# Separate arrival semaphore for the batch-1 input prefetch, with the matching Vector-engine wait

A Trainium2 kernel in raw Bass, reviewed for correctness before it was run.

## The reference

~~~python
import numpy as np
import jax
import jax.numpy as jnp
def _softmax(x, axis=-1):
    return jax.nn.softmax(x, axis=axis)
def _gelu(x):
    return jax.nn.gelu(x, approximate=True)
def _silu(x):
    return jax.nn.silu(x)
def _sigmoid(x):
    return jax.nn.sigmoid(x)
def _layernorm(x, axis=-1, eps=1e-05):
    m = jnp.mean(x, axis=axis, keepdims=True)
    v = jnp.var(x, axis=axis, keepdims=True)
    return (x - m) / jnp.sqrt(v + eps)
def _scatter_add(tgt, idx, src, axis=0):
    return tgt.at[idx].add(src)
def _segment_sum(src, seg, n):
    return jax.ops.segment_sum(src, seg, n)
kernel_name = 'mk_adj_resnorm_d4_adj_r2_0249e4'
def setup_inputs(seed: int=0):
    np.random.seed(seed)
    _w = jnp.asarray
    def _rec_inputs():
        import jax
        import jax.numpy as jnp
        _gk = jax.random.key(seed)
        x = 7.22e-05 + 1 * jax.random.normal(jax.random.fold_in(_gk, 1), (8, 1024, 128), jnp.float32)
        _w = (1.0 + jnp.arange(1024, dtype=jnp.float32)) ** (-0.5)
        _w = _w / _w.mean()
        _pij = jnp.clip(0.00390625 * _w[:, None] * _w[None, :], 0.0, 1.0)
        _a = jax.random.uniform(jax.random.fold_in(_gk, 2), (1024, 1024)) < _pij
        _a = jnp.logical_or(_a, jnp.eye(1024, dtype=bool))
        _af = _a.astype(jnp.float32)
        _af = _af * jax.random.uniform(jax.random.fold_in(_gk, 3), (1024, 1024), jnp.float32, 0.05, 1)
        adj = _af
        return (x, adj)
    x, adj = _rec_inputs()
    def _L0_gnn_setup():
        import jax, jax.numpy as jnp
        import numpy as np
        B, N, F_IN, F_OUT = (8, 4096, 128, 128)
        EPS = 1e-12
        key = jax.random.key(seed)
        k1, k2, k3, k4 = jax.random.split(key, 4)
        x = jax.random.normal(k1, (B, N, F_IN), dtype=jnp.float32)
        adj = jax.random.uniform(k2, (N, N), dtype=jnp.float32)
        weight = jax.random.normal(k3, (F_IN, F_OUT), dtype=jnp.float32) * 0.05
        bias = jax.random.normal(k4, (F_OUT,), dtype=jnp.float32) * 0.05
        return {'x': x, 'adj': adj, 'weight': weight, 'bias': bias}
    _L0_gnn_all = _L0_gnn_setup()
    _L0_gnn_in = {k: v for k, v in _L0_gnn_all.items() if k in ('weight', 'bias')}
    del _L0_gnn_all
    def _L1_gnn_setup():
        import jax, jax.numpy as jnp
        import numpy as np
        B, N, D = (4, 4096, 128)
        key = jax.random.key(seed)
        kx, ka, kq, kk, kv = jax.random.split(key, 5)
        x = jax.random.normal(kx, (B, N, D), dtype=jnp.float32)
        mask = (jax.random.uniform(ka, (N, N)) < 0.05).astype(jnp.float32)
        A_shape = jnp.clip(mask + jnp.eye(N, dtype=jnp.float32), 0.0, 1.0)
        q = jax.random.normal(kq, (D, D), dtype=jnp.float32)
        k = jax.random.normal(kk, (D, D), dtype=jnp.float32)
        v = jax.random.normal(kv, (D, D), dtype=jnp.float32)
        return {'x': x, 'A_shape': A_shape, 'q': q, 'k': k, 'v': v}
    _L1_gnn_all = _L1_gnn_setup()
    _L1_gnn_in = {k: v for k, v in _L1_gnn_all.items() if k in ('q', 'k', 'v')}
    del _L1_gnn_all
    def _L2_gnn_setup():
        import jax, jax.numpy as jnp
        import numpy as np
        B, N, D, OUT = (8, 1024, 128, 128)
        key = jax.random.key(seed)
        k1, k2, k3, k4, k5, k6 = jax.random.split(key, 6)
        stdv = 1.0 / np.sqrt(OUT)
        inputs = jax.random.normal(k1, (B, N, D), dtype=jnp.float32)
        relation = jax.random.normal(k2, (N, N), dtype=jnp.float32)
        gl = 1.0 / np.sqrt(2 * D + 1)
        g_w = jax.random.uniform(k3, (2 * D + 1,), minval=-gl, maxval=gl, dtype=jnp.float32)
        g_b = jax.random.uniform(k4, (), minval=-gl, maxval=gl, dtype=jnp.float32)
        weight = jax.random.uniform(k5, (D, OUT), minval=-stdv, maxval=stdv, dtype=jnp.float32)
        bias = jax.random.uniform(k6, (OUT,), minval=-stdv, maxval=stdv, dtype=jnp.float32)
        return {'inputs': inputs, 'relation': relation, 'g_w': g_w, 'g_b': g_b, 'weight': weight, 'bias': bias}
    _L2_gnn_all = _L2_gnn_setup()
    _L2_gnn_in = {k: v for k, v in _L2_gnn_all.items() if k in ('g_w', 'g_b', 'weight', 'bias')}
    del _L2_gnn_all
    def _L3_gnn_setup():
        import jax, jax.numpy as jnp
        import numpy as np
        B, N, CIN, COUT, K = (8192, 17, 128, 128, 3)
        def _cheb_basis(adj):
            n = adj.shape[0]
            d_inv_sqrt = jnp.sum(adj, axis=-1) ** (-0.5)
            eye = jnp.eye(n, dtype=adj.dtype)
            L = eye - d_inv_sqrt[:, None] * adj * d_inv_sqrt[None, :]
            T2 = 2.0 * (L @ L) - eye
            return jnp.stack([eye, L, T2])
        key = jax.random.key(seed)
        kx, ka, kw = jax.random.split(key, 3)
        x = jax.random.normal(kx, (B, N, CIN), dtype=jnp.float32)
        adj = jax.random.uniform(ka, (N, N), dtype=jnp.float32)
        weight = jax.random.normal(kw, (K, 1, CIN, COUT), dtype=jnp.float32) * 0.05
        bias = jnp.zeros((1, 1, COUT), dtype=jnp.float32)
        return {'x': x, 'adj': adj, 'weight': weight, 'bias': bias}
    _L3_gnn_all = _L3_gnn_setup()
    _L3_gnn_in = {k: v for k, v in _L3_gnn_all.items() if k in ('weight', 'bias')}
    del _L3_gnn_all
    return {'x': x, 'adj': adj, 'L0_gnn_weight': _L0_gnn_in['weight'], 'L0_gnn_bias': _L0_gnn_in['bias'], 'L1_gnn_q': _L1_gnn_in['q'], 'L1_gnn_k': _L1_gnn_in['k'], 'L1_gnn_v': _L1_gnn_in['v'], 'L2_gnn_g_w': _L2_gnn_in['g_w'], 'L2_gnn_g_b': _L2_gnn_in['g_b'], 'L2_gnn_weight': _L2_gnn_in['weight'], 'L2_gnn_bias': _L2_gnn_in['bias'], 'L3_gnn_weight': _L3_gnn_in['weight'], 'L3_gnn_bias': _L3_gnn_in['bias']}
def reference(x, adj, L0_gnn_weight, L0_gnn_bias, L1_gnn_q, L1_gnn_k, L1_gnn_v, L2_gnn_g_w, L2_gnn_g_b, L2_gnn_weight, L2_gnn_bias, L3_gnn_weight, L3_gnn_bias):
    import jax
    import jax.numpy as jnp
    def _L0_gnn_ref(x, adj, weight, bias):
        import jax, jax.numpy as jnp
        import numpy as np
        B, N, F_IN, F_OUT = (8, 4096, 128, 128)
        EPS = 1e-12
        y = jnp.einsum('nm,bmf->bnf', adj, x)
        y = y + x
        y = jnp.einsum('bnf,fo->bno', y, weight) + bias
        norm = jnp.sqrt(jnp.sum(y * y, axis=2, keepdims=True))
        y = y / jnp.maximum(norm, EPS)
        return y
    def _L1_gnn_ref(x, A_shape, q, k, v):
        import jax, jax.numpy as jnp
        import numpy as np
        B, N, D = (4, 4096, 128)
        input_dimension = x.shape[-1]
        Q = x @ q
        K = x @ k
        A = jnp.einsum('bnd,bmd->bnm', Q, K)
        A = A / jnp.sqrt(jnp.float32(input_dimension))
        A = jnp.tanh(A / 8.0) * 8.0
        A = jnp.exp(A) * A_shape
        A = A / jnp.sum(A, axis=-1, keepdims=True)
        out = A @ x @ v
        return out
    def _L2_gnn_ref(inputs, relation, g_w, g_b, weight, bias):
        import jax, jax.numpy as jnp
        import numpy as np
        B, N, D, OUT = (8, 1024, 128, 128)
        b, n, d = inputs.shape
        w_j = g_w[:d]
        w_i = g_w[d:2 * d]
        w_r = g_w[2 * d]
        sj = inputs @ w_j
        si = inputs @ w_i
        res = si[:, :, None] + sj[:, None, :] + relation[None] * w_r + g_b
        agg = jnp.einsum('bij,bjd->bid', res, inputs)
        return agg @ weight + bias
    def _L3_gnn_ref(x, adj, weight, bias):
        import jax, jax.numpy as jnp
        import numpy as np
        B, N, CIN, COUT, K = (8192, 17, 128, 128, 3)
        def _cheb_basis(adj):
            n = adj.shape[0]
            d_inv_sqrt = jnp.sum(adj, axis=-1) ** (-0.5)
            eye = jnp.eye(n, dtype=adj.dtype)
            L = eye - d_inv_sqrt[:, None] * adj * d_inv_sqrt[None, :]
            T2 = 2.0 * (L @ L) - eye
            return jnp.stack([eye, L, T2])
        mul_L = _cheb_basis(adj)
        h = jnp.einsum('knm,bmc->kbnc', mul_L, x)
        h = jnp.einsum('kbnc,kcd->kbnd', h, weight[:, 0])
        out = jnp.sum(h, axis=0) + bias
        return jax.nn.relu(out)
    x = _layernorm(x + _L0_gnn_ref(x, adj, L0_gnn_weight, L0_gnn_bias), axis=-1)
    x = _layernorm(x + _L1_gnn_ref(x, adj, L1_gnn_q, L1_gnn_k, L1_gnn_v), axis=-1)
    x = _layernorm(x + _L2_gnn_ref(x, adj, L2_gnn_g_w, L2_gnn_g_b, L2_gnn_weight, L2_gnn_bias), axis=-1)
    x = _layernorm(x + _L3_gnn_ref(x, adj, L3_gnn_weight, L3_gnn_bias), axis=-1)
    return x
_drawn_inputs = setup_inputs
def setup_inputs(seed=0):
    import zlib
    import numpy as np
    out = dict(_drawn_inputs(seed))
    spreads = {'L3_gnn_bias': (0.0, 0.1)}
    factors = {'L2_gnn_bias': 28.066}
    for name, (base, spread) in spreads.items():
        noise = np.random.default_rng([zlib.crc32(name.encode()), seed]).standard_normal(out[name].shape)
        drawn = base * np.exp(spread * noise) if base else spread * noise
        out[name] = jnp.asarray(drawn.astype(out[name].dtype))
    for name, factor in factors.items():
        out[name] = (out[name] * factor).astype(out[name].dtype)
    return out
~~~

## The kernel before

This version failed with a semaphore race:

~~~text
SemaphoreRace: SP (I-68) increments semaphore 104:x_in from 16 to 32 and is not ordered after DVE (I-1392)'s wait for it >= 16, which can be met by SP (I-52) (incremented it to 16) and also by this update: on hardware the wait may pass after either.
~~~

Parts that the change does not touch are left out, as marked.

~~~python
import concourse.bass as bass
from concourse import mybir
from contextlib import ExitStack
import numpy as np
F32 = mybir.dt.float32
F16 = mybir.dt.float16
U32 = mybir.dt.uint32
ALU = mybir.AluOpType
ACT = mybir.ActivationFunctionType
AX = mybir.AxisListType
B, N, D = 8, 1024, 128
P = 128
C = N // P
HALF = 512
EPS = 1e-5
NORM_FLOOR = 1e-12
MIN_MAX = 1e-30
POW2_MASK = 0x7F800000
X_UP = 16.0
SUM_UP = 4096.0
SJ_UP = 1024.0
W_DOWN = 1.0 / 32
R_DOWN = 1.0 / 256
Q_DOWN = 1.0 / 4
ADJ_UP = 256.0
LO_UP = 2048.0
P_UP = 16.0
Y0_DOWN = 1.0 / 1024
Y2_DOWN = 1.0 / 1024
TANH_CAP = 8.0
ROOT, ARG, SHIFT = 5, 6, 7
LN_ARG = (4, 4, 5, 4)
LN_LINKS = (5, 5, 6, 5)
DVE_COPIES = 1
END_PARTS = ((0, 6), (6, 8))
END = 4
L2_LINKS = 4
V_CHUNKS = 5
AVW = 130
RING = 4
AHEAD = 3
class Count:
    def __init__(self, eng, sem, b, per):
        self.eng, self.sem, self.base, self.per, self.n = eng, sem, b * per, per, 0
    def mark(self, ins):
        ins.then_inc(self.sem, 1)
        self.n += 1
    def wait(self):
        self.eng.wait_ge(self.sem, self.base + self.n)
    def link(self, ins):
        self.mark(ins)
        self.wait()
    def end(self):
        assert self.n == self.per, (self.n, self.per)
class Stage:
    def __init__(self, x3, xq, gr, pq, u, outb, acc):
        self.x3, self.xq, self.gr, self.pq, self.u, self.outb, self.acc = x3, xq, gr, pq, u, outb, acc
def adj_resnorm(nc, x, adj, w0, b0, q, k, v, gw, gb, w2, b2, w3, b3, out):
    ctx = ExitStack()
    with ctx:
        def sb(name, shape, dt=F32):
            return ctx.enter_context(nc.sbuf_tensor(name, shape, dt))
        def ps(name, shape):
            return ctx.enter_context(nc.psum_tensor(name, shape, F32))
        def sem(name):
            return ctx.enter_context(nc.semaphore(name))
        adjT = sb("adjT", [P, C, N])
        a_hi = sb("a_hi", [P, C, N], F16)
        a_lo = sb("a_lo", [P, C, N], F16)
        adj_rows = sb("adj_rows", [P, C, N])
        later = adj_rows[:].rearrange("p c n -> p (c n)").bitcast(F16)
        def late(first, size, **dims):
            inner, = dims
            return later[:, first:first + size].rearrange(f"p (a {inner}) -> p a {inner}", **dims)
        ident = sb("ident", [P, P])
        ident_up = sb("ident_up", [P, P], F16)
        ones = sb("ones", [P, P])
        w2_sb = sb("w2_sb", [P, D])
        w0s, ms, vs, w2s = (sb(n_, [P, 2, D], F16) for n_ in ("w0s", "ms", "vs", "w2s"))
        w3s = sb("w3s", [P, 3, 2, D], F16)
        wjp = sb("wjp", [P, 4])
        b0_bc, b2_bc, b3_bc, wj_bc, wi_bc = (sb(n_, [P, D]) for n_ in ("b0_bc", "b2_bc", "b3_bc", "wj_bc", "wi_bc"))
        wr_gb = sb("wr_gb", [P, 2])
        wmax, wpow, winv = (sb(n_, [P, 5]) for n_ in ("wmax", "wpow", "winv"))
        coef = sb("coef", [P, 8])
        c_w0, c_tanh, c_v, c_l2, c_u, c_o = (coef[:, j:j + 1] for j in range(6))
        deg, dis, dis2, root_deg, eps_deg, r_scale, q_scale = (sb(n_, [P, C]) for n_ in ("deg", "dis", "dis2", "root_deg", "eps_deg", "r_scale", "q_scale"))
        b3_rows = sb("b3_rows", [P, C, D])
        x0 = sb("x0", [P, C, D])
        xmax, xpow, xinv, c_y0 = (sb(n_, [P, 1]) for n_ in ("xmax", "xpow", "xinv", "c_y0"))
        x0s = sb("x0s", [P, 2, C, D], F16)
        yT = sb("yT", [P, 2, N], F16)
        x1T = sb("x1T", [P, 2, N], F16)
        xts = (x1T, late(0, 2 * N, n=N))
        gs = (sb("g", [P, 2, N], F16), late(2 * N, 2 * N, n=N))
        rs = late(4 * N, 2 * N, n=N)
        vhis = (sb("vhi", [P, C, AVW], F16), late(6 * N, C * AVW, w=AVW))
        vhss = (sb("vhs", [P, C, AVW], F16), late(6 * N + C * AVW, C * AVW, w=AVW))
        vlos = (sb("vlo", [P, C, D], F16), late(6 * N + 2 * C * AVW, C * D, d=D))
        att = sb("att", [P, RING, N])
        p_hi, p_lo = sb("p_hi", [P, RING, N], F16), sb("p_lo", [P, RING, N], F16)
        xas = (sb("xa", [P, C, D]), sb("xb1", [P, C, D]))
        w0_sb, q_sb, k_sb, v_sb, qT, kT, m_sb = (xas[1][:, j] for j in range(7))
        x2s = sb("x2s", [P, 2, C, D], F16)
        one_sj = sb("one_sj", [P, C, 3], F16)
        sj = sb("sj", [P, C])
        sig = sb("sig", [P, C])
        tmp = sb("tmp", [P, C, D])
        xs = sb("xs", [P, 4])
        xb = sb("xb", [P, 2, P])
        r2b = sb("r2b", [P, D])
        x3 = sb("x3", [P, C, D])
        w3_sb, w3c = x3[:, 0:3], x3[:, 3:6]
        xq = sb("xq", [P, 2, N], F16)
        pq = sb("pq", [P, C, D])
        u = sb("u", [P, C, D])
        outb = sb("outb", [P, C, D])
        stats = sb("stats", [P, 5, C, 2, 3])
        pair = sb("pair", [P, C, 2])
        minus_half = sb("minus_half", [P, C])
        small = sb("small", [P, 5, 8, C])
        rsum, rinv = sb("rsum", [P, 9]), sb("rinv", [P, C])
        junk = att[:].rearrange("p r n -> p (r n)").bitcast(F16)
        r0 = ps("r0", [P, N])
        r1 = ps("r1", [P, N])
        av = ps("av", [P, 3, HALF])
        m7 = ps("m7", [P, HALF])
        r2 = av[:].rearrange("p a n -> p (a n)")[:, 0:N]
        def cd(ap):
            return ap.rearrange("p (c d) -> p c d", c=C)
        z_all = Stage(x3, xq, rs, pq, u, outb, r0)
        z_end = Stage(cd(att[:, 0]), x1T, p_hi[:, 0:2], cd(att[:, 1]), cd(att[:, 2]), cd(att[:, 3]), r1)
        names = ("w_in bc_in wq_in iu_ok x_in ident_ok const_ok qk_t qk_c m_cp m_mm w_max w_sum w_red w_ok wj_c "
                 "tr adj_hi adj_cp adj_cv adj_lo deg_ok sc_ok b3_ok "
                 "norm_r dis_ok x_max x_sum x_st x_hi x_lo "
                 "y0_mm y0_hi y0_lo p0_mm e0_c e0 x1t_mm x1t_hi x1t_lo g_mm g_hi g_lo v_mm v_hi v_s v_lo "
                 "s_mm th ex pm ph pl av_mm e1a e1a_c x2_hi sj_c e1b "
                 "xx_mm xb_c xb_ok y2_mm y2_hi y2_lo rr_mm p2_mm l2_c x3t_mm x3t_hi x3t_lo "
                 "r_mm r_hi r_lo p_mm p_cp u_mm u_ok t_mm q_ok q_hi q_lo o_mm fa f_c stored").split()
        names += [f"ln{k_}{end}" for k_ in range(4) for end in ("", "_r", "_v", "_a")]
        S = {n_: sem(n_) for n_ in names}
        adj_in = [sem(f"adj_in{c}") for c in range(C)]
        block = ctx.enter_context(nc.Block())
        def half(h):
            return slice(h * HALF, (h + 1) * HALF)
        def chunk(c):
            return slice(c * P, (c + 1) * P)
        def half_chunks(h):
            return slice(h * C // 2, (h + 1) * C // 2)
        def is_first(i, n):
            return isinstance(i, int) and i == n
        def x0_of(b):
            return outb if b == 1 else x0
        x_v = x.rearrange("b (c p) d -> b p c d", p=P)
        @block.sync
        def _(sp):
            sp.dma_start(x0[:], x_v[0]).then_inc(S["x_in"], 16)
            adj_v = adj.rearrange("(c p) m -> c p m", p=P)
            for c in range(C):
                sp.dma_start(adj_rows[:, c, :], adj_v[c]).then_inc(adj_in[c], 16)
            for dst, src in ((b0_bc[:], b0), (b2_bc[:], b2), (b3_bc[:], b3.rearrange("a b d -> (a b d)")),
                             (wj_bc[:], gw[0:D]), (wi_bc[:], gw[D:2 * D]),
                             (wr_gb[:, 0:1], gw[2 * D:2 * D + 1]), (wr_gb[:, 1:2], gb)):
                sp.dma_start(dst, src.partition_broadcast(P)).then_inc(S["bc_in"], 16)
            sp.dma_start(x0_of(1)[:], x_v[1]).then_inc(S["x_in"], 16)
            out_v = out.rearrange("b (c p) d -> b p c d", p=P)
            sp.wait_ge(S["e0"], 1)
            sp.dma_start(x0[:], x_v[2]).then_inc(S["x_in"], 16)
            for i in range(2, B):
                if i < B - 1:
                    sp.wait_ge(S["e0"], i + 1)
                    sp.dma_start(x0[:], x_v[i + 1]).then_inc(S["x_in"], 16)
                sp.wait_ge(S["ln3_a"], i - 1)
                sp.dma_start(out_v[i - 2], outb[:]).then_inc(S["stored"], 16)
            sp.wait_ge(S["ln3_a"], B - 1)
            sp.dma_start(out_v[B - 2], outb[:]).then_inc(S["stored"], 16)
            for h, (first, end) in enumerate(END_PARTS):
                sp.wait_ge(S["ln3_v"], h + 1)
                sp.wait_ge(S["ln3_a"], B + h)
                sp.dma_start(out_v[B - 1][:, first:end], z_end.outb[:, first:end]).then_inc(S["stored"], 16)
            sp.wait_ge(S["stored"], 16 * (B + 1))
        @block.gpsimd
        def _(pool):
            nc.gpsimd.memset(ident[:], 0.0).then_inc(S["ident_ok"], 1)
            pool.wait_ge(S["ident_ok"], 1)
            nc.gpsimd.affine_select(out=ident[:], in_=ident[:], compare_op=ALU.not_equal, fill=1.0, base=0,
                                    pattern=[[-1, P]], channel_multiplier=1).then_inc(S["ident_ok"], 1)
            nc.gpsimd.memset(minus_half[:], -0.5).then_inc(S["ident_ok"], 1)
            pool.wait_ge(S["ident_ok"], 3)
            def inverse_root(dst, src):
                return nc.gpsimd.tensor_tensor(dst, src, minus_half[:], ALU.pow)
            def norm_root(k_, b):
                pool.wait_ge(S[f"ln{k_}"], LN_LINKS[k_] * b + LN_ARG[k_])
                inverse_root(small[:, k_, ROOT], small[:, k_, ARG]).then_inc(S[f"ln{k_}_r"], 1)
            def row_root(b):
                pool.wait_ge(S["e0_c"], 8 * (b + 1))
                inverse_root(small[:, 4, ROOT], small[:, 4, ARG]).then_inc(S["norm_r"], 1)
            row_root(0)
            norm_root(0, 0)
            pool.wait_ge(S["deg_ok"], C)
            inverse_root(dis[:], deg[:]).then_inc(S["dis_ok"], 1)
            row_root(1)
            norm_root(0, 1)
            norm_root(1, 0)
            for i in range(1, B - 1):
                norm_root(2, i - 1)
                if i >= 2:
                    norm_root(3, i - 2)
                row_root(i + 1)
                norm_root(0, i + 1)
                norm_root(1, i)
            norm_root(2, B - 2)
            norm_root(3, B - 3)
            norm_root(2, B - 1)
            norm_root(3, B - 2)
            for h, part in enumerate(END_PARTS):
                hc = slice(*part)
                pool.wait_ge(S["ln3"], LN_LINKS[3] * (B - 1) + LN_ARG[3] * (h + 1))
                nc.gpsimd.tensor_tensor(small[:, END, ROOT, hc], small[:, END, ARG, hc], minus_half[:, hc],
                                        ALU.pow).then_inc(S["ln3_r"], 1)
        @block.scalar
        def _(act):
            for dst, src in ((q_sb, q), (k_sb, k)):
                act.dma_start(dst, src).then_inc(S["wq_in"], 16)
            for dst, src in ((w0_sb, w0), (v_sb, v), (w2_sb[:], w2)):
                act.dma_start(dst, src).then_inc(S["w_in"], 16)
            act.dma_start(w3_sb, w3.rearrange("k o c d -> c (k o) d")).then_inc(S["w_in"], 16)
            def copy(dst, src, scale=1.0, **more):
                return nc.scalar.activation(dst, src, ACT.Copy, scale=scale, **more)
            def x0_hi(b):
                act.wait_ge(S["x_st"], 5 * (b + 1))
                copy(x0s[:, 0], x0_of(b)[:], xinv[:]).then_inc(S["x_hi"], 1)
            x0_hi(0)
            for c in range(C):
                act.wait_ge(S["tr"], c + 1)
                src = cd((r0[:], r2)[c % 2])
                copy(a_hi[:, :, chunk(c)], src, ADJ_UP).then_inc(S["adj_hi"], 1)
                if c == C - 1:
                    act.wait_ge(S["adj_lo"], C)
                if c >= DVE_COPIES:
                    copy(adjT[:, :, chunk(c)], src, LO_UP * P_UP).then_inc(S["adj_cp"], 1)
                if c == C - 3:
                    act.wait_ge(S["y0_mm"], 1)
                    copy(yT[:, 0, half(0)], r1[:, half(0)], Y0_DOWN).then_inc(S["y0_hi"], 1)
            def degrees(first, last_):
                for c in range(first, last_):
                    copy(junk[:, c * N:(c + 1) * N], adj_rows[:, c, :], accum_out=deg[:, c:c + 1]).then_inc(S["deg_ok"], 1)
            def bias_rows():
                act.wait_ge(S["bc_in"], 16 * 7)
                act.wait_ge(S["sc_ok"], 1)
                for c in range(C):
                    l_ = copy(b3_rows[:, c], b3_bc[:], root_deg[:, c:c + 1])
                l_.then_inc(S["b3_ok"], 1)
            def norm(k_, b, t, first):
                act.wait_ge(S[f"ln{k_}"], LN_LINKS[k_] * (b + 1))
                for j in range(first, C):
                    l_ = nc.scalar.activation(t[:, j], t[:, j], ACT.Identity, scale=small[:, k_, ROOT, j:j + 1],
                                              bias=small[:, k_, SHIFT, j:j + 1])
                l_.then_inc(S[f"ln{k_}_a"], 1)
            def copy_x2(b):
                act.wait_ge(S["ln1_v"], b + 1)
                act.wait_ge(S["ln1_a"], b + 1)
                if not is_first(b, 0):
                    act.wait_ge(S["y2_mm"], 2 * b)
                copy(x2s[:, 0], xas[b % 2][:], X_UP).then_inc(S["x2_hi"], 1)
            def y2_hi(b, h):
                act.wait_ge(S["y2_mm"], 2 * b + h + 1)
                copy(yT[:, 0, half(h)], r1[:, half(h)] if is_first(b, B - 1) else m7[:], Y2_DOWN).then_inc(S["y2_hi"], 1)
            def x3t_hi(z, b, h):
                act.wait_ge(S["x3t_mm"], 2 * b + h + 1)
                copy(z.xq[:, 0, half(h)], z.acc[:, half(h)], X_UP).then_inc(S["x3t_hi"], 1)
            def r_hi(z, b, h):
                act.wait_ge(S["r_mm"], 2 * b + h + 1)
                for j in range(h * C // 2, (h + 1) * C // 2):
                    l_ = copy(z.gr[:, 0, chunk(j)], r2[:, chunk(j)], r_scale[:, j:j + 1])
# ... lines 276 to 376 left out
                    x3t_hi(z_all, i - 1, h)
                for h in range(2):
                    r_hi(z_all, i - 1, h)
                if last:
                    act.wait_ge(S["q_lo"], 2 * (i - 1))
                p_copy(z_all, i - 1)
                if last:
                    norm(3, i - 2, outb, 0)
                q_hi(z_all, i - 1, 0)
                norm(0, i + 1, xas[(i + 1) % 2], V_CHUNKS)
                x1t_hi(i + 1, r1)
                q_hi(z_all, i - 1, 1)
                norm(1, i, xas[i % 2], V_CHUNKS)
                g_hi(i + 1, r2)
                v_hi(i + 1, r1)
                v_scaled(i + 1)
                copy_x2(i)
            start()
            back(1)
            for i in range(2, B - 1):
                front(i)
                back(i)
            front(B - 1)
            norm(1, B - 1, xas[(B - 1) % 2], V_CHUNKS)
            y2_hi(B - 2, 1)
            copy_x2(B - 1)
            norm(2, B - 2, x3, V_CHUNKS)
            act.wait_ge(S["p2_mm"], B - 1)
            for h in range(2):
                y2_hi(B - 1, h)
            act.wait_ge(S["o_mm"], 2 * (B - 2))
            for h in range(2):
                x3t_hi(z_all, B - 2, h)
            for h in range(2):
                r_hi(z_all, B - 2, h)
            act.wait_ge(S["q_lo"], 2 * (B - 2))
            p_copy(z_all, B - 2)
            norm(3, B - 3, outb, 0)
            norm(2, B - 1, z_end.x3, V_CHUNKS)
            for h in range(2):
                x3t_hi(z_end, B - 1, h)
            q_hi(z_all, B - 2, 0)
            q_hi(z_all, B - 2, 1)
            for h in range(2):
                r_hi(z_end, B - 1, h)
            p_copy(z_end, B - 1)
            for h in range(2):
                q_hi(z_end, B - 1, h)
            norm(3, B - 2, outb, 0)
            for h, (first, end) in enumerate(END_PARTS):
                act.wait_ge(S["ln3"], LN_LINKS[3] * (B - 1) + 2 * LN_ARG[3] + 1 + h)
                for j in range((first + end) // 2, end):
                    l_ = nc.scalar.activation(z_end.outb[:, j], z_end.outb[:, j], ACT.Identity,
                                              scale=small[:, END, ROOT, j:j + 1], bias=small[:, END, SHIFT, j:j + 1])
                l_.then_inc(S["ln3_a"], 1)
        @block.vector
        def _(dve):
            tt = nc.vector.tensor_tensor
            ts = nc.vector.tensor_scalar
            stt = nc.vector.scalar_tensor_tensor
            def row(ap, n=C):
                return ap.unsqueeze(1).to_broadcast([P, n, D])
            def chunk_stats(k_, src, chunks=range(C)):
                for j in chunks:
                    l_ = nc.vector.bn_stats(stats[:, k_, j].rearrange("p a k -> p (a k)"), src[:, j])
                return l_
            def ln_stats(k_, b, src):
                chunk_stats(k_, src).then_inc(S[f"ln{k_}"], 1)
            def ln_arg(k_, b, cs=slice(0, C), at=None, before=0):
                ch = Count(dve, S[f"ln{k_}"], b, LN_ARG[k_])
                ch.base, ch.n = LN_LINKS[k_] * b + before, 1
                ch.wait()
                at = k_ if at is None else at
                st, sm = stats[:, at, cs], small[:, at, :, cs]
                me, mo = st[:, :, 0, 1], st[:, :, 1, 1]
                tt(sm[:, 0], me, mo, ALU.subtract)
                ch.mark(stt(sm[:, 2], st[:, :, 0, 2], 0.0 if k_ == 3 else D * EPS, st[:, :, 1, 2], ALU.add, ALU.add))
                stt(sm[:, 4], me, -1.0, mo, ALU.mult, ALU.subtract)
                ch.wait()
                if k_ == 3:
                    stt(sm[:, 1], sm[:, 0], 0.25, sm[:, 0], ALU.mult, ALU.mult)
                    ch.link(stt(sm[:, 3], sm[:, 2], 1.0 / D, eps_deg[:, cs], ALU.mult, ALU.add))
                    ch.mark(tt(sm[:, ARG], sm[:, 3], sm[:, 1], ALU.add))
                else:
                    ch.link(stt(sm[:, 1], sm[:, 0], 0.25, sm[:, 0], ALU.mult, ALU.mult))
                    if k_ == 2:
                        ch.link(stt(sm[:, 3], sm[:, 2], 1.0 / D, sm[:, 1], ALU.mult, ALU.add))
                        ch.mark(tt(sm[:, ARG], sm[:, 3], dis2[:, cs], ALU.mult))
                    else:
                        ch.mark(stt(sm[:, ARG], sm[:, 2], 1.0 / D, sm[:, 1], ALU.mult, ALU.add))
                ch.end()
            def shift(sm):
                return stt(sm[:, SHIFT], sm[:, 4], 0.5, sm[:, ROOT], ALU.mult, ALU.mult)
            def ln_begin(k_, b, src):
                ln_stats(k_, b, src)
                ln_arg(k_, b)
            def ln_shift(k_, b):
                dve.wait_ge(S[f"ln{k_}_r"], b + 1)
                shift(small[:, k_]).then_inc(S[f"ln{k_}"], 1)
            def ln_norm(k_, b, t):
                dve.wait_ge(S[f"ln{k_}"], LN_LINKS[k_] * (b + 1))
                sm = small[:, k_]
                for j in range(V_CHUNKS):
                    l_ = ts(t[:, j], t[:, j], sm[:, ROOT, j:j + 1], sm[:, SHIFT, j:j + 1], ALU.mult, ALU.add)
                l_.then_inc(S[f"ln{k_}_v"], 1)
            nc.vector.memset(ones[:], 1.0)
            nc.vector.memset(one_sj[:, :, 0:1], 1.0)
            nc.vector.memset(vhis[0][:, :, D:D + 1], 1.0)
            nc.vector.memset(vhss[0][:, :, D:D + 1], 1.0 / LO_UP).then_inc(S["const_ok"], 1)
            def x0_max(b):
                dve.wait_ge(S["x_in"], 16 * (b + 1))
                nc.vector.tensor_reduce(xmax[:], x0_of(b)[:].rearrange("p c d -> p (c d)"), AX.X, ALU.max,
                                        apply_absolute_value=True).then_inc(S["x_max"], 1)
            def x0_scale_read(b):
                dve.wait_ge(S["x_sum"], b + 1)
                ts(xpow[:], m7[:, 4:5], MIN_MAX, None, ALU.max).then_inc(S["x_st"], 1)
            def x0_scales(b):
                ch = Count(dve, S["x_st"], b, 5)
                ch.n = 1
                ch.wait()
                ch.link(ts(xpow[:].bitcast(U32), xpow[:].bitcast(U32), POW2_MASK, None, ALU.bitwise_and))
                ch.link(nc.vector.reciprocal(xinv[:], xpow[:]))
                ch.mark(ts(c_y0[:], xpow[:], 1.0 / SUM_UP, None, ALU.mult))
                ch.mark(ts(xinv[:], xinv[:], SUM_UP, None, ALU.mult))
                ch.end()
            def x0_lo(b):
                dve.wait_ge(S["x_hi"], b + 1)
                stt(x0s[:, 1], x0_of(b)[:], xinv[:], x0s[:, 0], ALU.mult, ALU.subtract).then_inc(S["x_lo"], 1)
            x0_max(0)
            x0_scale_read(0)
            x0_scales(0)
            dve.wait_ge(S["qk_t"], 1)
            nc.vector.tensor_copy(qT, m7[:, 0:P])
            nc.vector.tensor_copy(kT, m7[:, P:2 * P]).then_inc(S["qk_c"], 1)
            x0_lo(0)
            dve.wait_ge(S["m_mm"], 1)
            nc.vector.tensor_copy(m_sb, m7[:, 2 * P:3 * P]).then_inc(S["m_cp"], 1)
            w_ch = Count(dve, S["w_red"], 0, 16)
            def weights_max():
                dve.wait_ge(S["w_in"], 16 * 4)
                tt(w3c[:, 2], w3_sb[:, 0], w3_sb[:, 1], ALU.add)
                nc.vector.tensor_copy(w3c[:, 0], w3_sb[:, 2])
                stt(w3c[:, 1], w3_sb[:, 2], 4.0, w3_sb[:, 1], ALU.mult, ALU.add).then_inc(S["m_cp"], 1)
                dve.wait_ge(S["m_cp"], 2)
                tt(w3c[:, 2], w3c[:, 2], w3_sb[:, 2], ALU.add).then_inc(S["m_cp"], 1)
                dve.wait_ge(S["m_cp"], 3)
                for j, w in enumerate((w0_sb, m_sb, v_sb, w2_sb[:], w3c.rearrange("p k d -> p (k d)"))):
                    nc.vector.tensor_reduce(wmax[:, j:j + 1], w, AX.X, ALU.max,
                                            apply_absolute_value=True).then_inc(S["w_max"], 1)
            def weights_scale():
                dve.wait_ge(S["w_sum"], 1)
                w_ch.link(ts(wpow[:], m7[:, 3 * P:3 * P + 5], MIN_MAX, None, ALU.max))
                w_ch.link(ts(wpow[:].bitcast(U32), wpow[:].bitcast(U32), POW2_MASK, None, ALU.bitwise_and))
                w_ch.link(nc.vector.reciprocal(winv[:], wpow[:]))
                w_ch.link(ts(winv[:], winv[:], SUM_UP, None, ALU.mult))
                xw = X_UP * SUM_UP
                ts(c_w0, wpow[:, 0:1], 1.0 / (ADJ_UP * Y0_DOWN * SUM_UP), None, ALU.mult)
                ts(c_tanh, wpow[:, 1:2], 1.0 / (X_UP * xw * W_DOWN * float(np.sqrt(float(D))) * TANH_CAP), None, ALU.mult)
                ts(c_v, wpow[:, 2:3], 1.0 / (xw * W_DOWN), None, ALU.mult)
                ts(c_u, wpow[:, 4:5], 1.0 / xw, None, ALU.mult)
                ts(c_o, wpow[:, 4:5], 1.0 / (xw * R_DOWN * Q_DOWN * ADJ_UP), None, ALU.mult)
            def weights_split(*which):
                parts = ((w0_sb, w0s[:, 0], w0s[:, 1]), (m_sb, ms[:, 0], ms[:, 1]),
                         (v_sb, vs[:, 0], vs[:, 1]), (w2_sb[:], w2s[:, 0], w2s[:, 1]),
                         (w3c, w3s[:, :, 0], w3s[:, :, 1]))
                for j in which:
                    w, hi, lo = parts[j]
                    w_ch.link(ts(hi, w, winv[:, j:j + 1], None, ALU.mult))
                    w_ch.mark(stt(lo, w, winv[:, j:j + 1], hi, ALU.mult, ALU.subtract))
            def gate_weights():
                ch = Count(dve, S["wj_c"], 0, 6)
                ch.link(nc.vector.tensor_reduce(wjp[:, 0:1], wj_bc[:], AX.X, ALU.add, apply_absolute_value=True))
                ch.link(ts(wjp[:, 1:2], wjp[:, 0:1], MIN_MAX, None, ALU.max))
                ch.link(ts(wjp[:, 1:2].bitcast(U32), wjp[:, 1:2].bitcast(U32), POW2_MASK, None, ALU.bitwise_and))
                ts(wjp[:, 3:4], wjp[:, 1:2], 1.0 / (X_UP * SJ_UP), None, ALU.mult)
                ch.link(nc.vector.reciprocal(wjp[:, 2:3], wjp[:, 1:2]))
                ch.link(ts(wjp[:, 2:3], wjp[:, 2:3], SJ_UP, None, ALU.mult))
                ch.link(ts(wj_bc[:], wj_bc[:], wjp[:, 2:3], None, ALU.mult))
                ch.end()
                w_ch.link(ts(c_l2, wpow[:, 3:4], 1.0 / (X_UP * SUM_UP * ADJ_UP * Y2_DOWN), None, ALU.mult))
                w_ch.mark(ts(c_l2, c_l2, wr_gb[:, 0:1], None, ALU.mult))
            dve.wait_ge(S["ident_ok"], 3)
            ts(ident_up[:], ident[:], ADJ_UP, None, ALU.mult).then_inc(S["iu_ok"], 1)
            for c in range(C):
                src = cd((r0[:], r2)[c % 2])
                if c < DVE_COPIES:
                    dve.wait_ge(S["adj_hi"], c + 1)
                    ts(adjT[:, :, chunk(c)], src, LO_UP * P_UP, None, ALU.mult).then_inc(S["adj_cv"], 1)
                    dve.wait_ge(S["adj_cv"], c + 1)
                if c == C - 1:
                    dve.wait_ge(S["adj_hi"], C)
                    l_ = stt(a_lo[:, :, chunk(c)], src, ADJ_UP, a_hi[:, :, chunk(c)], ALU.mult, ALU.subtract)
                else:
                    if c >= DVE_COPIES:
                        dve.wait_ge(S["adj_cp"], c + 1 - DVE_COPIES)
                    l_ = stt(a_lo[:, :, chunk(c)], adjT[:, :, chunk(c)], ADJ_UP / (LO_UP * P_UP), a_hi[:, :, chunk(c)],
                             ALU.mult, ALU.subtract)
                l_.then_inc(S["adj_lo"], 1)
                if c == 0:
                    weights_max()
                if c == 3:
                    weights_scale()
                    weights_split(0)
                if c == 5:
                    dve.wait_ge(S["y0_hi"], 1)
                    stt(yT[:, 1, half(0)], r1[:, half(0)], Y0_DOWN, yT[:, 0, half(0)], ALU.mult, ALU.subtract).then_inc(S["y0_lo"], 1)
            def row_scales():
                dve.wait_ge(S["dis_ok"], 1)
                tt(dis2[:], dis[:], dis[:], ALU.mult)
                stt(r_scale[:], dis[:], -R_DOWN, dis[:], ALU.mult, ALU.mult)
                stt(q_scale[:], dis[:], -1.0, dis[:], ALU.mult, ALU.mult)
                ts(eps_deg[:], deg[:], EPS, None, ALU.mult)
                nc.vector.memset(vhis[1][:, :, D:D + 1], 1.0)
                nc.vector.memset(vhss[1][:, :, D:D + 1], 1.0 / LO_UP)
                tt(root_deg[:], deg[:], dis[:], ALU.mult).then_inc(S["sc_ok"], 1)
            def split_lo(dst, src, scale, hi, name, count):
                dve.wait_ge(S[name + "_hi"], count)
                stt(dst, src, scale, hi, ALU.mult, ALU.subtract).then_inc(S[name + "_lo"], 1)
            def y2_lo(b, h):
                src = r1[:, half(h)] if is_first(b, B - 1) else m7[:]
                split_lo(yT[:, 1, half(h)], src, Y2_DOWN, yT[:, 0, half(h)], "y2", 2 * b + h + 1)
            def sums_read(b, src):
# ... lines 599 to 704 left out
            class Rows:
# ... lines 706 to 718 left out
                def arg(self):
# ... lines 720 to 722 left out
                    ch.link(tt(small[:, 4, 0], pair[:, :, 0], pair[:, :, 1], ALU.add))
                    ch.mark(ts(small[:, 4, ARG], small[:, 4, 0], NORM_FLOOR * NORM_FLOOR, None, ALU.max))
                    ch.end()
                def residual(self):
                    dve.wait_ge(S["norm_r"], self.b + 1)
                    for j in range(C):
                        l_ = stt(self.xa[:, j], self.xa[:, j], small[:, 4, ROOT, j:j + 1], x0_of(self.b)[:, j], ALU.mult, ALU.add)
                    l_.then_inc(S["e0"], 1)
                    dve.wait_ge(S["e0"], self.b + 1)
            def start():
                x0_max(1)
                dve.wait_ge(S["bc_in"], 16 * 7)
                rows = Rows(0)
                rows.begin()
# ... lines 737 to 825 left out
            def relu_residual(i):
                dve.wait_ge(S["fa"], 2 * (i - 1))
                if i > 2:
                    dve.wait_ge(S["stored"], 16 * (i - 2))
                stt(outb[:], u[:], 0.0, x3[:], ALU.max, ALU.add).then_inc(S["f_c"], 1)
            def front(i):
                nxt = i < B - 1
# ... lines 833 to 978 left out
            dve.wait_ge(S["stored"], 16 * (B - 2))
            stt(outb[:], u[:], 0.0, x3[:], ALU.max, ALU.add).then_inc(S["f_c"], 1)
            dve.wait_ge(S["f_c"], B - 1)
            ln_begin(3, B - 2, outb)
            ln_shift(3, B - 2)
            z = z_end
            def end_part(h, first, end):
# ... lines 986 to 988 left out
                dve.wait_ge(S["fa"], 2 * B - 1 + h)
                stt(z.outb[:, hc], z.u[:, hc], 0.0, z.x3[:, hc], ALU.max, ALU.add).then_inc(S["f_c"], 1)
                dve.wait_ge(S["f_c"], B + h)
                chunk_stats(END, z.outb, range(first, end)).then_inc(S["ln3"], 1)
# ... lines 993 to 1008 left out
        def _(pe):
            mm = nc.tensor.matmul
            pe.wait_ge(S["x_max"], 1)
            pe.wait_ge(S["const_ok"], 1)
            mm(m7[:, 4:5], ones[:], xmax[:], start=True, stop=True).then_inc(S["x_sum"], 1)
            pe.wait_ge(S["ident_ok"], 3)
            pe.wait_ge(S["wq_in"], 32)
            pe.wait_ge(S["x_st"], 1)
            nc.tensor.transpose(m7[:, 0:P], q_sb, ident[:])
            nc.tensor.transpose(m7[:, P:2 * P], k_sb, ident[:]).then_inc(S["qk_t"], 1)
            def split_product(dst, s_hi, s_lo, m_hi, m_lo, start, stop):
                mm(dst, s_hi, m_hi, start=start, stop=False, skip_group_check=True)
# ... lines 1021 to 1039 left out
            def adj_x0(h, first=0, last_=C, dst=r1, at=None):
                own = [m for m in range(C) if m // (C // 2) == h]
                order = own + [m for m in range(C) if m not in own]
                for n_ in range(first, last_):
                    m = order[n_]
                    l_ = split_product(dst[:, half(h if at is None else at)], x0s[:, 0, m], x0s[:, 1, m], a_hi[:, m, half(h)],
                                       a_lo[:, m, half(h)], n_ == 0, n_ == C - 1)
                    if m in own:
                        for part in range(2):
                            mm(dst[:, chunk(m if at is None else m % (C // 2))], x0s[:, part, m], ident_up[:], start=False, stop=False,
                               skip_group_check=True)
                if last_ == C:
                    l_.then_inc(S["y0_mm"], 1)
            def adj_x2_part(b, part, dst=None):
                h, m0 = part // 4, 2 * (part % 4)
                if part == 4 and dst is None:
                    pe.wait_ge(S["y2_lo"], 2 * b + 1)
                dst = m7[:] if dst is None else dst[:, half(h)]
                for m in range(m0, m0 + 2):
                    l_ = split_product(dst, x2s[:, 0, m], x2s[:, 1, m], a_hi[:, m, half(h)], a_lo[:, m, half(h)],
# ... lines 1060 to 1082 left out
            for c in range(C):
# ... lines 1084 to 1092 left out
                if c == 0:
                    pe.wait_ge(S["qk_c"], 1)
                    mm(m7[:, 2 * P:3 * P], qT, kT, start=True, stop=True).then_inc(S["m_mm"], 1)
                if c == 2:
                    pe.wait_ge(S["x_lo"], 1)
                    pe.wait_ge(S["iu_ok"], 1)
                    pe.wait_ge(S["w_max"], 5)
                    mm(m7[:, 3 * P:3 * P + 5], ones[:], wmax[:], start=True, stop=True).then_inc(S["w_sum"], 1)
                if c >= 2:
                    adj_x0_chunk(c - 2)
# ... lines 1103 to 1146 left out
            def start():
                pe.wait_ge(S["w_red"], 6)
                layer0_half(0, 0, r1)
                adj_x0_chunk(C - 1)
# ... lines 1151 to 1156 left out
                adj_x0(1, 4, 6, av[:, 2], 0)
                pe.wait_ge(S["w_red"], 10)
                g_product(0, r2)
                adj_x0(1, 6, C, av[:, 2], 0)
# ... lines 1161 to 1214 left out
            def front(i):
# ... lines 1216 to 1249 left out
                if nxt:
# ... lines 1251 to 1255 left out
                    attend(i, 7)
                else:
                    attend(i, 5)
                    attend(i, 6)
# ... lines 1260 to 1354 left out
_INS = ["x", "adj", "L0_gnn_weight", "L0_gnn_bias", "L1_gnn_q", "L1_gnn_k", "L1_gnn_v", "L2_gnn_g_w", "L2_gnn_g_b",
        "L2_gnn_weight", "L2_gnn_bias", "L3_gnn_weight", "L3_gnn_bias"]
def kernel(**inputs):
# ... lines 1358 to 1363 left out
    for name in _INS:
# ... lines 1365 to 1368 left out
        args.append(nc.dram_tensor(f"in_{name}", a.shape, _mybir.dt.from_np(a.dtype), kind="ExternalInput").ap())
    args.append(nc.dram_tensor("out_0", (B, N, D), _mybir.dt.float32, kind="ExternalOutput").ap())
# ... lines 1371 to 1374 left out
~~~

## The change

The kernel loads batch 0 of `x` into `x0` and prefetches batch 1 into the still idle `outb`, so that batch 1's first layer can start early. Both loads counted on `x_in`, and the detector refused a wait that either of them could meet. The change gives the prefetch its own semaphore, `x1_in`. `x_in` keeps the chain of loads that reuse `x0`, and the waits in `x0_max` are renumbered to suit.

~~~diff
--- before.py
+++ after.py
@@ -129,9 +129,9 @@
         def cd(ap):
             return ap.rearrange("p (c d) -> p c d", c=C)
         z_all = Stage(x3, xq, rs, pq, u, outb, r0)
         z_end = Stage(cd(att[:, 0]), x1T, p_hi[:, 0:2], cd(att[:, 1]), cd(att[:, 2]), cd(att[:, 3]), r1)
-        names = ("w_in bc_in wq_in iu_ok x_in ident_ok const_ok qk_t qk_c m_cp m_mm w_max w_sum w_red w_ok wj_c "
+        names = ("w_in bc_in wq_in iu_ok x_in x1_in ident_ok const_ok qk_t qk_c m_cp m_mm w_max w_sum w_red w_ok wj_c "
                  "tr adj_hi adj_cp adj_cv adj_lo deg_ok sc_ok b3_ok "
                  "norm_r dis_ok x_max x_sum x_st x_hi x_lo "
                  "y0_mm y0_hi y0_lo p0_mm e0_c e0 x1t_mm x1t_hi x1t_lo g_mm g_hi g_lo v_mm v_hi v_s v_lo "
                  "s_mm th ex pm ph pl av_mm e1a e1a_c x2_hi sj_c e1b "
@@ -161,9 +161,9 @@
             for dst, src in ((b0_bc[:], b0), (b2_bc[:], b2), (b3_bc[:], b3.rearrange("a b d -> (a b d)")),
                              (wj_bc[:], gw[0:D]), (wi_bc[:], gw[D:2 * D]),
                              (wr_gb[:, 0:1], gw[2 * D:2 * D + 1]), (wr_gb[:, 1:2], gb)):
                 sp.dma_start(dst, src.partition_broadcast(P)).then_inc(S["bc_in"], 16)
-            sp.dma_start(x0_of(1)[:], x_v[1]).then_inc(S["x_in"], 16)
+            sp.dma_start(x0_of(1)[:], x_v[1]).then_inc(S["x1_in"], 16)
             out_v = out.rearrange("b (c p) d -> b p c d", p=P)
             sp.wait_ge(S["e0"], 1)
             sp.dma_start(x0[:], x_v[2]).then_inc(S["x_in"], 16)
             for i in range(2, B):
@@ -483,9 +483,12 @@
             nc.vector.memset(one_sj[:, :, 0:1], 1.0)
             nc.vector.memset(vhis[0][:, :, D:D + 1], 1.0)
             nc.vector.memset(vhss[0][:, :, D:D + 1], 1.0 / LO_UP).then_inc(S["const_ok"], 1)
             def x0_max(b):
-                dve.wait_ge(S["x_in"], 16 * (b + 1))
+                if b == 1:
+                    dve.wait_ge(S["x1_in"], 16)
+                else:
+                    dve.wait_ge(S["x_in"], 16 * max(b, 1))
                 nc.vector.tensor_reduce(xmax[:], x0_of(b)[:].rearrange("p c d -> p (c d)"), AX.X, ALU.max,
                                         apply_absolute_value=True).then_inc(S["x_max"], 1)
             def x0_scale_read(b):
                 dve.wait_ge(S["x_sum"], b + 1)
~~~

## The check

The check is the build for the chip, then a run in the instruction-level simulator with its race detector on. The run must end, and the outputs must be finite and agree with the reference within bounds. The ways it can end:

A. it passes
B. a data race: two accesses to the same memory (SBUF, PSUM or DRAM) that nothing orders, a PSUM bank conflict among them
C. a semaphore race: a wait that different increments can meet, or an increment or clear that is not ordered with a wait and can change what the wait sees
D. deadlock or hang: instructions wait on each other for ever, whether the build finds the cycle, the simulator stops, or the run times out
E. NaN or inf turns up in an output or on the way
F. wrong values: finite, but they differ from the reference by more than the check allows
G. a read of memory that was never written or still holds another tile's data, or an access out of bounds
H. the build refuses the kernel: no space, an operand or instruction that the hardware rules do not allow, or a check of the builder such as low-precision accumulation
I. the chip stops the program with an error

## The review, before the run

**The reported fault.** In the old code the batch-0 and batch-1 loads were both in flight on `x_in`, while `x0_max(0)` waited for 16. The Trainium skill's page "DMA: Bandwidth & Descriptors" says each participating engine posts its own increment. Partial completions of two DMAs can therefore add up to 16, which calls for one semaphore per in-flight slot. The prefetch now increments only `x1_in`, once, and the only visible wait on it is `dve.wait_ge(S["x1_in"], 16)`. That pair is closed.

**Counts on `x_in`.**
- The loads are batch 0 (to 16), batch 2 (to 32), then `x_v[i + 1]` for i = 2..6. The last five are batches 3..7, to 48, 64, 80, 96 and 112.
- The waits are `16 * max(b, 1)`: b=0 gives 16, b=2 gives 32, b=3 gives 48, and b=7 gives 112.
- Each wait equals the total after its own load. None asks for the old 128.

**Each later `x_in` update against the earlier wait.**
- The batch-2 load follows `sp.wait_ge(S["e0"], 1)`. `e0` is raised by `residual(0)` on DVE, after `x0_max(0)` has passed its wait for 16.
- The load of batch i+1 follows `e0 >= i + 1`, that is `residual(i)`, which comes after DVE's wait for batch i.
- At most one `x_in` DMA is in flight at a time, so no second update can meet an older wait.

**Buffer `x0`.** Its readers are `x0_max`, ACT's `x0_hi`, `x0_lo` and `residual`. `x0_lo` waits on `x_hi`, so ACT's read is ordered before `e0`. Overwriting after `e0` is safe.

**Buffer `outb`.**
- The DMA writes batch 1. DVE acquires it through `x1_in`, and ACT acquires it through `x_st >= 10`, which DVE raises afterwards.
- The first compute write is `relu_residual(2)`. It comes after `residual(1)` on DVE, and `x0_lo(1)` has already waited for ACT's read.
- It needs no `stored` wait at i = 2, because no store has been issued yet.
- `z_end.outb` lies in `att`, so it does not alias.

**`stored`.** There are six loop stores, one for batch 6 and two end parts, so 9 × 16 = 144 = `16 * (B + 1)`. `relu_residual(i)` waits for `16 * (i - 2)`. The next store follows through `ln3_a`, so it is ordered after that wait. Before batch 6, DVE waits for 96, which is exactly the six loop stores.

**Other shared DMA semaphores.** The visible waits on `bc_in` (112), `wq_in` (32) and `w_in` (64) are for the complete total. Each `adj_in` belongs to one load.

**Resources.** There are 103 names plus 8 `adj_in`, so 111 semaphores. `x_in` is the fifth name and had number 104, so numbering appears to start at 100 and ends near 210, below 256. No SBUF or PSUM changes.

**Numerics.** Scales, splits and layouts are unchanged. `xmax` is rewritten for batch 1 only after `x0_scale_read(0)` has waited for `x_sum`.

**Least trust.** The weakest place is the startup overlap that the early batch-1 load makes possible. The old run stopped at an early semaphore update, so later parts of this arrangement may never have run.
- `x0s`, `xinv`, `c_y0` and `m7[:, 4:5]` are single buffers. Batch 1 can now reach them without waiting for `e0` of batch 0.
- `xinv` is covered, because `x0_lo(0)` waits for ACT.
- `x0s` needs ACT's `x0_hi(1)` to come after PE has finished batch 0's second half. A preceding wait for `y0_mm >= 2` would give that, but those lines are not shown.
- `c_y0` needs batch 0's `rows.begin()` to come before `x0_scales(1)`. `start()` calls `x0_max(1)` and then `rows.begin()`, which suits this order, but the call to `x0_scales(1)` is not visible.
- A mistake here would be a data race or wrong values. Nothing visible shows one.

**Deadlock.** SP needs `e0 >= 1` before loading batch 2 and `e0 >= 3` before loading batch 3. Neither needs the load it gates. The `ln3_a` waits between later loads look consistent with the Pool order.

Chances: A 0.68, B 0.11, C 0.06, D 0.05, E 0.01, F 0.06, G 0.01, H 0.01, I 0.01.

Forecast: A

## The result

The version deadlocked.

~~~text
DeadlockException: Deadlock detected!
simulate(): machine quiescent with 27 timeline(s) still parked — deadlock:
  core 0 I-10712: parked on SemWait { wait: SyncWait { sync_type: semaphore, id: 165, ant_name: Some("y2_lo"), wait_mode: sem_ge_imm, wait_value: Some(14), wait_reg: None }, receive_overhead_ns: 12 }
  core 0 I-11779: parked on DeviceAcquire { device: Engine { engine: Pool, component: WAIT_STAGE }, role: OTHER, parts: DeviceParts { mask: 65535, mode: 0 } }
  core 0 I-1283: parked on SemWait { wait: SyncWait { sync_type: semaphore, id: 191, ant_name: Some("ln1"), wait_mode: sem_ge_imm, wait_value: Some(40), wait_reg: None }, receive_overhead_ns: 8 }
  core 0 I-1284: parked on DeviceAcquire { device: Engine { engine: Activation, component: WAIT_STAGE }, role: OTHER, parts: DeviceParts { mask: 65535, mode: 0 } }
  core 0 I-1285: parked on DeviceAcquire { device: Engine { engine: Activation, component: WAIT_STAGE }, role: OTHER, parts: DeviceParts { mask: 65535, mode: 0 } }
  core 0 I-1287: parked on DeviceAcquire { device: Engine { engine: Activation, component: WAIT_STAGE }, role: OTHER, parts: DeviceParts { mask: 65535, mode: 0 } }
  core 0 I-1290: parked on DeviceAcquire { device: Engine { engine: Activation, component: WAIT_STAGE }, role: OTHER, parts: DeviceParts { mask: 65535, mode: 0 } }
  core 0 I-182: parked on SemWait { wait: SyncWait { sync_type: semaphore, id: 195, ant_name: Some("ln2"), wait_mode: sem_ge_imm, wait_value: Some(41), wait_reg: None }, receive_overhead_ns: 35 }
  core 0 I-184: parked on DeviceAcquire { device: Engine { engine: Pool, component: WAIT_STAGE }, role: OTHER, parts: DeviceParts { mask: 65535, mode: 0 } }
  core 0 I-186: parked on DeviceAcquire { device: Engine { engine: Pool, component: WAIT_STAGE }, role: OTHER, parts: DeviceParts { mask: 65535, mode: 0 } }
  core 0 I-188: parked on DeviceAcquire { device: Engine { engine: Pool, component: WAIT_STAGE }, role: OTHER, parts: DeviceParts { mask: 65535, mode: 0 } }
  core 0 I-190: parked on DeviceAcquire { device: Engine { engine: Pool, component: WAIT_STAGE }, role: OTHER, parts: DeviceParts { mask: 65535, mode: 0 } }
  core 0 I-192: parked on DeviceAcquire { device: Engine { engine: Pool, component: WAIT_STAGE }, role: OTHER, parts: DeviceParts { mask: 65535, mode: 0 } }
  core 0 I-3553: parked on SemWait { wait: SyncWait { sync_type: semaphore, id: 192, ant_name: Some("ln1_r"), wait_mode: sem_ge_imm, wait_value: Some(8), wait_reg: None }, receive_overhead_ns: 7 }
[cut]
~~~

## The repair

A later version passed the same check. Against the failing version:

~~~diff
--- before.py
+++ after.py
@@ -203,18 +203,19 @@
             norm_root(0, 1)
             norm_root(1, 0)
             for i in range(1, B - 1):
                 norm_root(2, i - 1)
                 if i >= 2:
                     norm_root(3, i - 2)
                 row_root(i + 1)
                 norm_root(0, i + 1)
                 norm_root(1, i)
+            norm_root(1, B - 1)
             norm_root(2, B - 2)
             norm_root(3, B - 3)
             norm_root(2, B - 1)
             norm_root(3, B - 2)
             for h, part in enumerate(END_PARTS):
                 hc = slice(*part)
                 pool.wait_ge(S["ln3"], LN_LINKS[3] * (B - 1) + LN_ARG[3] * (h + 1))
                 nc.gpsimd.tensor_tensor(small[:, END, ROOT, hc], small[:, END, ARG, hc], minus_half[:, hc],
                                         ALU.pow).then_inc(S["ln3_r"], 1)
~~~

## Why

**The fault.** Pool never takes the reciprocal root for layer 1 of the last batch. The `k_ = 1` calls in the failing version are `norm_root(1, 0)` before the loop and `norm_root(1, i)` in `for i in range(1, B - 1)`. With `B = 8` the loop gives i = 1..6. That is batches 0..6, seven calls, and each adds one to `ln1_r`. After the loop the code goes straight to `norm_root(2, B - 2)`.

The other roots are complete. `row_root` and `norm_root(0, ...)` reach batch 7 through `i + 1`, and `norm_root(2, ...)` runs over 0..5, then 6 and 7. Layer 3 has batches 0..6 and then the two end parts.

**Who needs the eighth.** `ln_shift(k_, b)` on DVE waits with `dve.wait_ge(S[f"ln{k_}_r"], b + 1)`. For layer 1 of batch 7 that is `ln1_r` >= 8. The log shows this wait parked, and the counter cannot pass 7.

**The other waits, along the chain of dependence.**
- DVE comes first. Layer 1 adds five to `ln1` per batch: one for the statistics, three in `ln_arg`, one for the shift. Seven batches give 35 and batch 7's argument gives 39. The shift would make 40, but it stands behind the `ln1_r` wait.
- ACT reaches `norm(1, B - 1, xas[(B - 1) % 2], V_CHUNKS)` and waits for 5 * 8 = 40 on `ln1`. That is the parked wait on `ln1` with value 40. Behind it in ACT's order stands `y2_hi(B - 2, 1)`.
- That copy feeds the fourteenth `y2_lo` (2 * 6 + 1 + 1), which DVE writes only after `y2_hi` reaches 14. The parked `y2_lo` wait with value 14 fits this. Its line is left out; the one wait on `y2_lo` that is printed belongs to PE.
- Pool has finished its loop and stands at `norm_root(2, B - 2)`, waiting for 6 * 6 + 5 = 41 on `ln2`, as the log says. Only DVE's layer-2 statistics and argument for batch 6 raise `ln2` that far, and DVE is stopped. Five calls remain after this one. The log lists five even-numbered instructions, I-184 to I-192, queued behind I-182.

So DVE waits for Pool's eighth `ln1_r`, for which no instruction exists. ACT and Pool wait for DVE, and the `y2_lo` waiter waits on work behind ACT's parked wait.

**What the change did.** The diff touches `x_in`, `x1_in` and `x0_max`, and no Pool line. The call was already missing in the version before. That run stopped at the semaphore race; this run shows no race and reached layer 1 of the last batch. That the older version would also have hung follows from its code, but is not run.

**The repair.** The one added line is `norm_root(1, B - 1)`, placed before `norm_root(2, B - 2)`. It waits for 5 * 7 + 4 = 39 on `ln1`, which DVE supplies before its shift, and it raises `ln1_r` to 8. DVE can then write the fortieth `ln1` and ACT can go on. The line computes `small[:, 1, ROOT]` for batch 7, a value the normalisation needs, so it is a cure. The repair has no other line.

The place matters too. Put after `norm_root(2, B - 2)`, the call would leave Pool waiting for an `ln2` value that DVE produces only after passing the `ln1_r` wait. The log supports this, since Pool sits short of 41 while DVE is parked; that placement is not run.

**Not settled.** The DVE call of `ln_shift` for layer 1 of batch 7 is in left-out lines, and the parked list is cut. Neither affects the count of seven against eight.

## On a chip

It would hang on a chip as well: DVE's wait for 8 on `ln1_r` has only seven increments in the program, whatever the timing. This rests on the code, and on the Trainium skill's page "Debugging Trainium Hangs", which names unsatisfiable semaphore waits as a cause of kernel hangs. No chip run is shown.

## The review in hindsight

The review missed the fault. Its deadlock paragraph checked SP's `e0` waits and then said "The `ln3_a` waits between later loads look consistent with the Pool order." That took Pool's order as complete without counting its calls per layer. The counting had been done for DMA semaphores (`x_in`, `x1_in`, `stored`) and stopped there.

The review also wrote that "later parts of this arrangement may never have run". That was the right warning, but it was followed only into the startup overlap and closed with "A mistake here would be a data race or wrong values." Apart from its stores, the tail of the last batch was not walked, and D got 0.05.

Printed lines were enough. The whole `gpsimd` block was there: one `norm_root(1, 0)` plus `norm_root(1, i)` for i = 1..6 makes seven. ACT's `norm(1, B - 1, xas[(B - 1) % 2], V_CHUNKS)` needs `ln1` at 40, and the fifth increment per batch comes from `ln_shift`, which waits for `b + 1` on `ln1_r`. Eight wanted against seven given shows the hang without the left-out DVE call.

Its reading of the `x_in` fix held: this run reported no race and got as far as the last batch.

## What to carry to other kernels

When a change removes an error that stopped an earlier run, treat everything after that stop as untested, and count every semaphore through the last trip, not only the ones the change touches. In a software-pipelined loop that handles one layer at `i + 1`, another at `i` and another at `i - 1`, list for each layer the batches covered by prologue, loop and epilogue; each list must reach the last batch. Then check that an epilogue call stands before any wait on its engine that depends on that call's result.
